# A change to a kernel

A Trainium2 kernel in Tile for eight cores. Each change is traced through the code before it is run; then its result is given, and at the end why.

## The inputs

From the reference program:

~~~python
kernel_name = 'mk_conv_preact_d2_conv_nchw384_25aa02'
def setup_float32(seed: int = 0):
    np.random.seed(seed)
    _w = jnp.asarray
    def _rec_inputs():
        import jax
        import jax.numpy as jnp
        _gk = jax.random.key(0)
        x = -0.0001538 + 1 * jax.random.normal(jax.random.fold_in(_gk, 1), (4, 384, 64, 64), jnp.float32)
        return x
    x = _rec_inputs()
    def _L0_conv_setup():
        import jax, jax.numpy as jnp
        import numpy as np
        DIM = 384
        D_STATE = 16
        D_CONV = 4
        EXPAND = 2
        D_INNER = EXPAND * DIM
        DT_RANK = DIM // 16
        B_SZ, H_SP, W_SP = (4, 64, 64)
        def _silu(v):
            return v * jax.nn.sigmoid(v)
        key = jax.random.key(0)
        ks = jax.random.split(key, 12)
        s = lambda k, shape, scale: jax.random.normal(k, shape, dtype=jnp.float32) * scale
        x = jax.random.normal(ks[0], (B_SZ, DIM, H_SP, W_SP), dtype=jnp.float32)
        inputs = {'x': x, 'ln_w': jnp.ones((DIM,), jnp.float32), 'ln_b': jnp.zeros((DIM,), jnp.float32), 'in_proj_w': s(ks[1], (2 * D_INNER, DIM), DIM ** (-0.5)), 'conv_w': s(ks[2], (D_INNER, 1, D_CONV), D_CONV ** (-0.5)), 'conv_b': s(ks[3], (D_INNER,), 0.02), 'x_proj_w': s(ks[4], (DT_RANK + 2 * D_STATE, D_INNER), D_INNER ** (-0.5)), 'dt_w': s(ks[5], (D_INNER, DT_RANK), DT_RANK ** (-0.5)), 'dt_b': s(ks[6], (D_INNER,), 0.5) - 4.0, 'A_log': jnp.log(jnp.broadcast_to(jnp.arange(1, D_STATE + 1, dtype=jnp.float32), (D_INNER, D_STATE))), 'D': jnp.ones((D_INNER,), jnp.float32), 'out_proj_w': s(ks[7], (DIM, D_INNER), D_INNER ** (-0.5))}
        return inputs
    _L0_conv_all = _L0_conv_setup()
    _L0_conv_in = {k: v for k, v in _L0_conv_all.items() if k in ('ln_w', 'ln_b', 'in_proj_w', 'conv_w', 'conv_b', 'x_proj_w', 'dt_w', 'dt_b', 'A_log', 'D', 'out_proj_w', )}
    del _L0_conv_all
    def _L1_conv_setup():
        import jax, jax.numpy as jnp
        import numpy as np
        K, P, S, HEADS = (3, 1, 2, 12)
        key = jax.random.key(0)
        ks = jax.random.split(key, 6)
        B, C, H, W = (8, 384, 64, 64)
        k4h = K ** 4 * HEADS
        return {'x': jax.random.normal(ks[0], (B, C, H, W), jnp.float32), 'attn_w': jax.random.normal(ks[1], (k4h, C), jnp.float32) * 0.02, 'attn_b': jnp.zeros((k4h,), jnp.float32), 'conv_w': jax.random.normal(ks[2], (K * K * C, C), jnp.float32) * np.sqrt(2.0 / (K * K * C)), 'proj_w': jax.random.normal(ks[3], (C, C), jnp.float32) * 0.02, 'proj_b': jnp.zeros((C,), jnp.float32)}
    _L1_conv_all = _L1_conv_setup()
    _L1_conv_in = {k: v for k, v in _L1_conv_all.items() if k in ('attn_w', 'attn_b', 'conv_w', 'proj_w', 'proj_b', )}
    del _L1_conv_all
    return {
        "x": x,
        "L0_conv_ln_w": _L0_conv_in["ln_w"],
        "L0_conv_ln_b": _L0_conv_in["ln_b"],
        "L0_conv_in_proj_w": _L0_conv_in["in_proj_w"],
        "L0_conv_conv_w": _L0_conv_in["conv_w"],
        "L0_conv_conv_b": _L0_conv_in["conv_b"],
        "L0_conv_x_proj_w": _L0_conv_in["x_proj_w"],
        "L0_conv_dt_w": _L0_conv_in["dt_w"],
        "L0_conv_dt_b": _L0_conv_in["dt_b"],
        "L0_conv_A_log": _L0_conv_in["A_log"],
        "L0_conv_D": _L0_conv_in["D"],
        "L0_conv_out_proj_w": _L0_conv_in["out_proj_w"],
        "L1_conv_attn_w": _L1_conv_in["attn_w"],
        "L1_conv_attn_b": _L1_conv_in["attn_b"],
        "L1_conv_conv_w": _L1_conv_in["conv_w"],
        "L1_conv_proj_w": _L1_conv_in["proj_w"],
        "L1_conv_proj_b": _L1_conv_in["proj_b"],
    }
def setup_inputs():
    return {k: jnp.asarray(v).astype(jnp.bfloat16) for k, v in setup_float32(0).items()}
~~~

## The kernel

This version passes the check below. Parts that the changes do not touch are left out, as marked.

~~~python
import numpy as np
import concourse.bass as bass
from concourse import mybir
from concourse.replica_groups import get_cc_xor_peer_info
BF = mybir.dt.bfloat16
F32 = mybir.dt.float32
ALU = mybir.AluOpType
ACT = mybir.ActivationFunctionType
AX = mybir.AxisListType
ET = mybir.EngineType
T = 512
NCH = 8
NS = 16
# ... lines 14 to 24 left out
def _bf16(a):
    import ml_dtypes
    return np.asarray(a, dtype=np.float32).astype(ml_dtypes.bfloat16)
def kernel(tc, ins, outs):
    nc = tc.nc
    out = outs[0]
    sync = nc.sync
# ... lines 32 to 38 stand in the diff
    flag[1, :, 1] = 1.0
    flag[0, :, 2] = 1.0
    flag[1, :8, 2] = 1.0
    flag_d = nc.inline_tensor(flag, name="flagc")
    xin = ins["x"][0].rearrange("(t p) h w -> t p (h w)", p=128)
    R_d = [nc.dram_tensor(f"red{k}", [128, 8, 3 * T], BF, kind="Internal") for k in range(NCH)]
    D_d = [nc.dram_tensor(f"bdiag{h}", [128, 4, 128, 8], BF, kind="Internal") for h in range(2)]
# ... lines 46 to 53 left out
    imask_d = nc.inline_tensor(im, name="imaskc")
    v_d = nc.dram_tensor("v_d", [544, 9, 384], BF, kind="Internal")
    at_d = nc.dram_tensor("at_d", [544, 9, 108], BF, kind="Internal")
    X1_d = nc.dram_tensor("x1pad", [384, 68 * 64], BF, kind="Internal")
    with tc.sbuf_pool(name="keep", bufs=1) as keep:
        ident = keep.tile([128, 128], BF, name="ident")
        ones_row = keep.tile([1, 128], BF, name="ones_row")
        V.memset(ones_row[:], 1.0)
        onesm = keep.tile([128, 128], BF, name="onesm")
# ... lines 63 to 69 stand in the diff
        hflat = hbuf[:].rearrange("p a f -> p (a f)")
        convT = hflat[:, 0:10368].rearrange("p (t k o) -> p t k o", t=3, k=9)
        attnT = hflat[:, 10752:13668].rearrange("p (t o) -> p t o", t=3)
        projT = hflat[:, 13668:14820].rearrange("p (t o) -> p t o", t=3)
        xf = hflat[:, 14848:21568].rearrange("p (t r w) -> p t r w", t=3, r=35)
# ... lines 75 to 89 stand in the diff
            V.tensor_tensor(var[:], g[:, :, 1], var[:], ALU.subtract)
            V.tensor_scalar(var[:], var[:], 0.0, 1e-5, ALU.max, ALU.add)
            S.activation(var[:], var[:], ACT.Sqrt)
            V.reciprocal(s, var[:])
            V.scalar_tensor_tensor(b, g[:, :, 0], -1.0, s, ALU.mult, ALU.mult)
        with tc.sbuf_pool(name="mw", bufs=1) as mw, tc.sbuf_pool(name="ma", bufs=2) as ma, \
                tc.psum_pool(name="psm", bufs=2) as psm:
# ... lines 97 to 108 left out
            sb1 = mw.tile([128, 6], F32, name="sb1")
# ... lines 110 to 117 left out
            def ln_stats(psum, tb0, tb1):
                n = tb1 - tb0
                lp = psum.tile([128, 512], F32, name="m")
                for tb in range(tb0, tb1):
                    sl = slice(128 * tb, 128 * tb + 128)
                    o = 6 * (tb - tb0)
                    for kt in range(3):
                        PE.matmul(lp[:, o:o + 4], xall[:, kt, sl], coef[:, kt, 0:2, :].rearrange("p a b -> p (a b)"),
                                  start=(kt == 0), stop=(kt == 2))
                    for kt in range(3):
                        PE.matmul(lp[:, o + 4:o + 6], xsq[:, kt, sl], coef[:, kt, 2, :], start=(kt == 0), stop=(kt == 2))
                v = lp[:, 0:6 * n].rearrange("p (t c) -> p t c", c=6)
                m_, q_, w_ = lnsum[:, 0, tb0:tb1], lnsum[:, 1, tb0:tb1], lnvar[:, tb0:tb1]
                V.tensor_reduce(m_, v[:, :, 0:2], axis=AX.X, op=ALU.add)
                V.tensor_reduce(q_, v[:, :, 2:6], axis=AX.X, op=ALU.add)
                V.tensor_scalar(m_, m_, bsum[:, 0:1], 1.0 / 384.0, ALU.add, ALU.mult)
                V.tensor_scalar(q_, q_, bsum[:, 1:2], 1.0 / 384.0, ALU.add, ALU.mult)
                V.tensor_tensor(w_, m_, m_, ALU.mult)
                V.tensor_tensor(w_, q_, w_, ALU.subtract)
                V.tensor_scalar(w_, w_, 0.0, 1e-5, ALU.max, ALU.add)
                S.activation(w_, w_, ACT.Sqrt)
                V.reciprocal(w_, w_)
                V.tensor_copy(rstd[:, tb0:tb1], w_)
            with tc.sbuf_pool(name="pw", bufs=1) as pw, tc.psum_pool(name="pps", bufs=4) as pps:
                wn = pw.tile([128, 6, 384], BF, name="wn")
                xpn = pw.tile([56, 384], BF, name="xpn")
                cwn = pw.tile([128, 3, 4], BF, name="cwn")
                cbn = pw.tile([128, 3], BF, name="cbn")
                lnw = pw.tile([128, 3], BF, name="lnw")
                lnb = pw.tile([128, 3], BF, name="lnb")
                dtn = pw.tile([128, 3, 24], BF, name="dtn")
                dtbn = pw.tile([128, 3], BF, name="dtbn")
                aln = pw.tile([128, 3, NS], BF, name="aln")
                dn = pw.tile([128, 3], BF, name="dn")
                on = pw.tile([128, 3, 384], BF, name="on")
# ... lines 153 to 158 left out
                S.dma_start(out=ident[:], in_=ident_d[:, :])
# ... lines 160 to 162 left out
                for i, off in enumerate((hb * 384, 768 + hb * 384)):
# ... lines 164 to 167 left out
                S.dma_start(out=lnw[:], in_=ins["L0_conv_ln_w"].rearrange("(t p) -> p t", p=128))
                S.dma_start(out=lnb[:], in_=ins["L0_conv_ln_b"].rearrange("(t p) -> p t", p=128))
                S.dma_start(out=gmask[:], in_=gmask_d[:, :, :].rearrange("t p c -> p t c"))
# ... lines 171 to 178 left out
                sync.dma_start(out=flags[:], in_=flag_d[bass.ds(hb, 1), :, :].rearrange("a p f -> p (a f)"))
                st1 = pw.tile([128, 3, 2, 2], F32, name="st1")
                junk = pw.tile([128, 2048], BF, name="junk")
                for i, (ct, q) in enumerate(pieces_):
                    sl = slice(2048 * q, 2048 * q + 2048)
                    V.tensor_scalar(junk[:], xall[:, ct, sl], 1.0, 0.0, ALU.mult, ALU.add, accum_out=st1[:, ct, 0, q:q + 1])
                    if i == 2:
                        V.scalar_tensor_tensor(xsq[:, ct, sl], xall[:, ct, sl], 1.0, xall[:, ct, sl], ALU.mult, ALU.mult,
# ... lines 187 to 193 stand in the diff
                V.tensor_tensor(cf[:, :, 2], sb1[:, 0:3], sb1[:, 0:3], ALU.mult)
                V.tensor_copy(coef[:, :, :, 0], cf[:])
                V.tensor_tensor(coef[:, :, :, 1], cf[:], coef[:, :, :, 0], ALU.subtract)
                bb = pw.tile([128, 3, 2], F32, name="bb")
                V.tensor_copy(bb[:, :, 0], sb1[:, 3:6])
                V.tensor_tensor(bb[:, :, 1], sb1[:, 3:6], sb1[:, 3:6], ALU.mult)
                bp_ = pps.tile([128, 512], F32, name="m")
                for ct in range(3):
                    PE.matmul(bp_[:, 0:2], onesf[:], bb[:, ct, :], start=(ct == 0), stop=(ct == 2))
                V.tensor_copy(bsum[:], bp_[:, 0:2])
                ln_stats(pps, 0, 4)
                lnw32 = pw.tile([128, 3], F32, name="lnw32")
                V.tensor_copy(lnw32[:], lnw[:])
                wT = pw.tile([128, 3, 768], BF, name="wT")
                wS = pw.tile([128, 3, 768], BF, name="wS")
                for ct in range(3):
                    tp = pps.tile([128, 1024], BF, name="m")
                    for et in range(6):
                        PE.transpose(tp[:, 128 * et:128 * et + 128], wn[:, et, 128 * ct:128 * ct + 128], ident[:])
                    V.tensor_copy(wT[:, ct, :], tp[:, 0:768])
                    V.tensor_scalar(wS[:, ct, :], wT[:, ct, :], lnw32[:, ct:ct + 1], None, ALU.mult)
                wbp = pps.tile([128, 512], F32, name="m")
                for et in range(6):
                    for ct in range(3):
                        PE.matmul(wbp[:, et:et + 1], wT[:, ct, 128 * et:128 * et + 128], lnb[:, ct:ct + 1],
                                  start=(ct == 0), stop=(ct == 2))
                V.tensor_copy(wb[:], wbp[:, 0:6])
                for e0 in range(0, 768, 384):
                    cm = pps.tile([128, 512], F32, name="m")
                    for ct in range(3):
                        PE.matmul(cm[:, 0:384], onesm[:], wS[:, ct, e0:e0 + 384], start=(ct == 0), stop=(ct == 2))
                    for ct in range(3):
                        V.scalar_tensor_tensor(inT[:, ct, e0:e0 + 384], cm[:, 0:384], -1.0 / 384.0, wS[:, ct, e0:e0 + 384],
                                               ALU.mult, ALU.add)
                V.tensor_scalar(fident[:], ident[:], flags[:, 0:1], None, ALU.mult)
                tp = pps.tile([128, 1024], BF, name="m")
                for i in range(3):
                    PE.transpose(tp[:, 64 * i:64 * i + 56], xpn[:, 128 * i:128 * i + 128], ident[0:56, 0:56])
                V.tensor_copy(xpT[:], tp[:, 0:192].rearrange("p (a b) -> p a b", b=64)[:, :, 0:56])
                cw32 = pw.tile([128, 3, 4], F32, name="cw32")
# ... lines 234 to 236 left out
                for i in range(3):
                    for k in range(4):
                        V.tensor_scalar(cdiag[:, i, k, :], ident[:], cw32[:, i, k:k + 1], None, ALU.mult)
                tp = pps.tile([128, 1024], BF, name="m")
                for j in range(3):
                    PE.transpose(tp[0:24, 128 * j:128 * j + 128], dtn[:, j, :], ident[:])
                V.tensor_copy(dtT[:], tp[0:24, 0:384])
                S.activation(aneg[:], aln[:], ACT.Exp)
                V.tensor_scalar(aneg[:], aneg[:], -1.0, None, ALU.mult)
                V.tensor_copy(anegT[:], aneg[:].rearrange("p j n -> p n j"))
                zd = pw.tile([128, 4096], BF, name="zd")
# ... lines 248 to 253 left out
                d32 = pw.tile([128, 3], F32, name="d32")
                V.tensor_copy(d32[:], dn[:])
                for j in range(3):
                    V.tensor_scalar(ddiag[:, j, :], ident[:], d32[:, j:j + 1], None, ALU.mult)
                for j in range(3):
                    tp = pps.tile([128, 1024], BF, name="m")
                    for ct in range(3):
                        PE.transpose(tp[:, 128 * ct:128 * ct + 128], on[:, ct, 128 * j:128 * j + 128], ident[:])
                    V.tensor_copy(outT[:, j, :], tp[:, 0:384])
            with (
                tc.sbuf_pool(name="ms", bufs=1) as ms,
                tc.psum_pool(name="psb", bufs=3) as psb,
                tc.psum_pool(name="psy", bufs=1) as psy,
            ):
# ... lines 268 to 270 left out
                SL = 3 * NS
# ... lines 272 to 275 left out
                def weight_pieces():
# ... lines 277 to 279 left out
                    for k in range(9):
                        for ot in range(3):
                            r0 = 384 * k + 128 * ot
                            yield ins["L1_conv_conv_w"][r0:r0 + 128, :], 128, convT_d[k, :, :, 128 * ot:128 * ot + 128], 1.0
# ... lines 284 to 288 left out
                def weight_load():
                    nxt = next(pieces, None)
                    if nxt is not None:
                        src, rows, dst, scale = nxt
                        t = ma.tile([128, 384], BF, name="wload")
                        sync.dma_start(out=t[0:rows, :], in_=src)
                        loaded.append((t, rows, dst, scale))
                def weight_piece():
                    if loaded:
                        t, rows, dst, scale = loaded.pop(0)
                        tp = psm.tile([128, 1024], BF, name="m")
                        for ct in range(3):
                            PE.transpose(tp[:, 128 * ct:128 * ct + rows], t[0:rows, 128 * ct:128 * ct + 128], ident[0:rows, 0:rows])
                        def evac():
                            w = ma.tile([128, 3, 128], BF, name="wst")
                            S.mul(w[:, :, 0:rows], tp[:, 0:384].rearrange("p (a b) -> p a b", b=128)[:, :, 0:rows], scale)
                            sync.dma_start(out=dst, in_=w[:, :, 0:rows])
                        later.append(evac)
                    weight_load()
                def carry(kc, g0, g1):
                    V.tensor_tensor(state[kc]["cy"][:, g0:g1], state[kc]["a0"][:].rearrange("p n j -> p (n j)")[:, g0:g1],
                                    hbuf[:, g0:g1, T - 1], ALU.mult)
                def load_xo(kc):
                    if kc < NCH:
                        state[kc]["xo"] = ma.tile([128, 3, T], BF, name="xo", bufs=3)
                        sync.dma_start(out=state[kc]["xo"][:], in_=xin[:, :, T * kc:T * kc + T].rearrange("t p f -> p t f"))
                def feed(kc):
                    d = state[kc]
                    items = []
                    def load():
# ... lines 319 to 327 left out
                        def evac():
                            d["rb"] = ma.tile([128, T], BF, name="rb", bufs=1)
# ... lines 330 to 381 left out
                    def xswap():
                        inc = pc.remote_dma_broadcast_einops(
                            X_d[kc][:, :, :], d["xd"][:], remote_sem=pc.sems[NCH + kc], repeat="R p f -> S p R f")
                        pc.wait_inc(pc.sems[NCH + kc], inc, acquire=[X_d[kc][:, :, :]])
# ... lines 386 to 392 left out
                    def btrans():
# ... lines 394 to 396 left out
                        def evac():
                            bt = ma.tile([128, 4, NS], BF, name="bt")
                            S.copy(bt[:], bp[:, 0:256].rearrange("p (a b) -> p a b", b=64)[:, :, 24:40])
                            d["cb"], d["D"] = [], []
                            for h in range(2):
# ... lines 402 to 404 left out
                                D = ma.tile([128, 4, 128, 8], BF, name="D", bufs=3)
                                sync.dma_start(out=D[:], in_=v)
                                d["D"].append(D)
                                for c2 in (2 * h, 2 * h + 1):
                                    cb = ma.tile([128, 4, T], BF, name="cb", bufs=5)
                                    sync.dma_start(out=cb[:], in_=C_d[kc][4 * c2:4 * c2 + 4, :].unsqueeze(0).to_broadcast([128, 4, T]))
                                    d["cb"].append(cb)
                        later.append(evac)
                    items.append((30, btrans))
                    def delta(j):
                        p = psm.tile([128, 512], F32, name="m")
                        PE.matmul(p[:], dtT[:, 128 * j:128 * j + 128], d["xd"][0:24, :], start=True, stop=True)
                        def evac():
                            if j == 0:
                                d["dt"] = ma.tile([128, 3, T], BF, name="dt")
                            S.activation(d["dt"][:, j, :], p[:], ACT.Softplus, bias=dtb[:, j:j + 1])
# ... lines 421 to 423 left out
                    def mulu():
                        d["u"] = ma.tile([128, 3, T], BF, name="u", bufs=1)
                        V.tensor_tensor(d["u"][:], d["dt"][:], d["xc"][:], ALU.mult)
                    items.append((38, mulu))
                    def decay():
                        d["a0"] = ma.tile([128, NS, 3], F32, name="a0")
                        V.tensor_tensor(d["a0"][:], anegT[:], d["dt"][:, :, 0].unsqueeze(1).to_broadcast([128, NS, 3]), ALU.mult)
                        later.append(lambda: S.activation(d["a0"][:], d["a0"][:], ACT.Exp))
# ... lines 432 to 435 left out
                    def utrans(tb):
                        if tb == 0:
                            d["uT"] = ma.tile([128, 4, 384], BF, name="uT")
                        tp = psm.tile([128, 1024], BF, name="m")
                        for a in range(2):
                            for j in range(3):
                                PE.transpose(tp[:, 384 * a + 128 * j:384 * a + 128 * j + 128],
                                             d["u"][:, j, 128 * (tb + a):128 * (tb + a) + 128], ident[:])
                        later.append(lambda: S.copy(d["uT"][:, tb:tb + 2, :].rearrange("p a b -> p (a b)"), tp[:, 0:768]))
# ... lines 445 to 454 left out
                def finish(k):
# ... lines 456 to 458 left out
                    def gated(j):
                        d["yg"][j] = ms.tile([128, T], BF, name=f"yg{j}")
                        V.tensor_tensor(d["yg"][j][:], d["y"][j][:], d["sz"][j][:], ALU.mult)
                    for j in range(3):
                        items.append((j + 2, lambda j=j: gated(j)))
                    def outproj(ct):
                        if ct == 0:
                            d["po"] = ms.tile([128, 3, T], BF, name="po")
                        p = psm.tile([128, 512], F32, name="m")
                        for j in range(3):
                            PE.matmul(p[:], outT[:, j, 128 * ct:128 * ct + 128], d["yg"][j][:], start=(j == 0), stop=False)
                        PE.matmul(p[:], fident[:], d["xo"][:, ct, :], start=False, stop=True)
                        later.append(lambda: S.copy(d["po"][:, ct, :], p[:]))
# ... lines 472 to 474 left out
                    def exchange():
                        inc = pc.remote_dma_broadcast_einops(
                            R_d[k][:, :, :], d["po"][:].rearrange("p t f -> p (t f)"),
                            remote_sem=pc.sems[k], repeat="R p f -> S p R f")
                        pc.wait_inc(pc.sems[k], inc, acquire=[R_d[k][:, :, :]])
                        d["xs"] = ms.tile([128, 3, T], BF, name="xs")
                        sync.dma_start(out=d["xs"][:], in_=R_d[k][:, bass.ds((pid // 2) * 2 + (1 - hb), 1), :].rearrange("p a (t f) -> p (a t) f", t=3))
                    items.append((11, exchange))
                    def combine(ct):
                        G.tensor_tensor(d["xs"][:, ct, :], d["xs"][:, ct, :], d["po"][:, ct, :], ALU.add)
# ... lines 485 to 489 left out
                    def stats(ct):
                        V.bn_stats(st2[:, ct, k, :], d["xs"][:, ct, :])
# ... lines 492 to 494 left out
                NG = SL * NCH
# ... lines 496 to 499 left out
                def emit_exp(g):
                    d, k, n, j = loc(g)
                    a = ms.tile([128, T], F32, name="a", bufs=LA + 1)
                    S.activation(a[:], d["dt"][:, j, :], ACT.Exp, scale=aneg[:, j, n:n + 1])
                    at_[g] = a
                def emit_b(g):
                    if g >= NG:
# ... lines 507 to 510 left out
                    for i, tb in enumerate(tbs):
                        PE.matmul(bp[:, 128 * tb:128 * tb + 128], d["uT"][:, tb, 128 * j:128 * j + 128],
                                  d["D"][n // 8][:, tb, :, n % 8], start=True, stop=(k == 0 or i != len(tbs) - 4))
                        if k and i == len(tbs) - 4:
                            PE.matmul(bp[:, 0:1], ident[:], d["cy"][:, 3 * n + j:3 * n + j + 1], start=False, stop=True)
                    bt_[g] = bp
                def emit_scan(g):
                    d, k, n, j = loc(g)
# ... lines 519 to 525 stand in the diff
                        return
                    d, k, n, j = loc(g)
                    if n == 0:
                        d.setdefault("y", [None] * 3)[j] = psy.tile([128, 512], F32, name=f"y{j}")
                        PE.matmul(d["y"][j][:], ddiag[:, j, :], d["xc"][:, j, :], start=True, stop=False)
                    PE.matmul(d["y"][j][:], ident[:], hct.pop(g)[:], start=False, stop=(n == NS - 1))
                def flush():
                    todo = list(later)
# ... lines 534 to 536 left out
                pr7 = ms.tile([128, 3, T], BF, name="pr7")
                def preload(s):
                    x1v = X1_d.rearrange("(t p) f -> p t f", p=128)
                    if s == 26:
                        for k in range(9):
                            sync.dma_start(out=convT[:, :, k, :], in_=convT_d[k])
                    if s == 35:
# ... lines 544 to 546 left out
                        abf = ab[0:1].rearrange("p a b -> p (a b)")
                        sync.dma_start(out=abf[:, 0:972], in_=ins["L1_conv_attn_b"].rearrange("(o f) -> o f", o=1))
                        pb = ma.tile([128, NS, 3], BF, name="pb", bufs=1)
                        sync.dma_start(out=pb[:, 0, :], in_=ins["L1_conv_proj_b"].rearrange("(t p) -> p t", p=128))
                        sync.dma_start(out=imask[:], in_=imask_d[:, :])
                        state[7]["ab"] = abf, pb
                        state[7]["xe"] = ma.tile([128, 3, T], BF, name="xr", bufs=1)
# ... lines 554 to 560 stand in the diff
                    if s == 47:
                        for r0, r1 in ((0, 25), (33, 35)):
                            sync.dma_start(out=xf[:, :, r0:r1, :].rearrange("p t r w -> p t (r w)"),
                                           in_=x1v[:, :, bass.ds(hb * 2048 + 64 * r0, 64 * (r1 - r0))])
                def last_outproj():
                    d = state[NCH - 1]
                    d["po"] = ms.tile([128, 3, T], BF, name="po")
                    ps = [psm.tile([128, 512], F32, name="m") for _ in range(2)]
                    for ct in range(2):
                        PE.matmul(ps[ct][:], fident[:], d["xo"][:, ct, :], start=True, stop=False)
                    yg = []
                    for g in range(NG - YL, NG - 3):
                        emit_y(g)
                    for j in range(3):
                        emit_y(NG - 3 + j)
                        yg.append(ms.tile([128, T], BF, name=f"yg{j}"))
                        V.tensor_tensor(yg[j][:], d["y"][j][:], d["sz"][j][:], ALU.mult)
                        if j == 1:
                            ps.append(psb.tile([128, 512], F32, name="b"))
                            PE.matmul(ps[2][:], fident[:], d["xo"][:, 2, :], start=True, stop=False)
                            for ct in range(3):
                                PE.matmul(ps[ct][:], outT[:, 0, 128 * ct:128 * ct + 128], yg[0][:], start=False, stop=False)
                            for ct in range(3):
                                PE.matmul(ps[ct][:], outT[:, 1, 128 * ct:128 * ct + 128], yg[1][:], start=False, stop=False)
                    for ct in range(3):
                        PE.matmul(ps[ct][:], outT[:, 2, 128 * ct:128 * ct + 128], yg[2][:], start=False, stop=True)
                    dummy = ms.tile([128, 1], F32, name="dummy")
                    S.activation(dummy[:], onesf[:, 0:1], ACT.Sqrt)
                    S.copy(d["po"][:, 0, :], ps[0][:])
                    V.tensor_copy(d["po"][:, 1, :], ps[1][:])
                    S.copy(d["po"][:, 2, :], ps[2][:])
                def last_exchange():
                    d = state[NCH - 1]
                    total = None
                    for arm in tc.SwitchCoreId([ET.Pool], n=128):
                        peer = get_cc_xor_peer_info(arm.logical, 1)
                        n = bin(peer.peer_dma_mask).count("1")
                        assert total in (None, n)
                        total = n
                        pc.remote_dma(pr7[:].rearrange("p t f -> p (t f)"), d["po"][:].rearrange("p t f -> p (t f)"),
                                      remote_sem=pc.sems[NCH - 1], pid=peer.peer_pid, routing_id=peer.peer_routing_id,
                                      dma_engine_mask=peer.peer_dma_mask)
                    pc.wait_inc(pc.sems[NCH - 1], total, acquire=[pr7[:]])
                    po = d["po"]
                    for ct in range(3):
# ... lines 606 to 613 stand in the diff
                    gates = [it for it in first if it[0] in (16, 18, 20)]
                    first = [it for it in first if it[0] not in (16, 18, 20)]
                    for s, f in first:
                        f()
                        flush()
                        if s == 19:
                            for _, g_ in gates:
                                g_()
                                flush()
                            ln_stats(psm, 4, 32)
# ... lines 624 to 630 left out
                    for k in range(NCH):
                        items = (finish(k - 1) if k else []) + (feed(k + 1) if k + 1 < NCH else [])
                        for s in range(SL):
                            g = SL * k + s
                            want = min(g + LA, NG - 1)
# ... lines 636 to 645 left out
                            for s_, f in items:
                                if s_ == s:
                                    f()
                            if k == NCH - 1:
                                preload(s)
                    last_outproj()
                  last_exchange()
# ... lines 653 to 686 stand in the diff
                tc.psum_pool(name="psv", bufs=2) as psv,
                tc.psum_pool(name="pso", bufs=2) as pso,
                tc.psum_pool(name="psq", bufs=2) as psq,
            ):
                scale = float(32 ** -0.5)
                def vconv(tl):
                    r0, nr = 4 * tl, (4 if tl < 4 else 1)
                    m = 32 * nr
                    vt = lwk.tile([128, 9, 384], BF, name="vt", bufs=1)
                    for q in range(9):
# ... lines 697 to 706 stand in the diff
                            S.copy(vt[0:m, q, :], p[0:m, 0:384])
                    sync.dma_start(out=v_d[128 * tl:128 * tl + m], in_=vt[0:m])
                def attn(tl):
                    p0 = 128 * tl
                    m = min(128, 544 - p0)
                    lg = psl.tile([128, 1024], F32, name="lg")
                    for a, b in ((0, 512), (512, 972)):
                        for ct in range(3):
                            PE.matmul(lg[0:m, a:b], pf[:, ct, p0:p0 + m], attnT[:, ct, a:b], start=(ct == 0), stop=False)
                        PE.matmul(lg[0:m, a:b], ones_row[:, 0:m], attnb[:, a:b], start=False, stop=True)
                    mx = lwk.tile([128, 108], F32, name="mx")
                    V.tensor_reduce(mx[0:m, :], lg[0:m, 0:972].rearrange("p (q h) -> p h q", q=9), axis=AX.X, op=ALU.max)
                    sb = lwk.tile([128, 9, 108], F32, name="sb", bufs=1)
                    V.tensor_tensor(sb[0:m], lg[0:m, 0:972].rearrange("p (q h) -> p q h", q=9),
                                    mx[0:m, :].unsqueeze(1).to_broadcast([m, 9, 108]), ALU.subtract)
                    ex = lwk.tile([128, 9, 108], BF, name="ex", bufs=1)
                    S.activation(ex[0:m], sb[0:m], ACT.Exp, scale=scale)
                    sm = lwk.tile([128, 108], F32, name="sm")
                    V.tensor_reduce(sm[0:m, :], ex[0:m].rearrange("p q h -> p h q"), axis=AX.X, op=ALU.add)
                    rc = lwk.tile([128, 108], F32, name="rc")
                    V.reciprocal(rc[0:m, :], sm[0:m, :])
                    if tl == 4:
                        V.tensor_scalar(rc[0:m, :], rc[0:m, :], flags[0:m, 2:3], None, ALU.mult)
                    rcb = lwk.tile([128, 108], BF, name="rcb")
                    V.tensor_copy(rcb[0:m, :], rc[0:m, :])
                    at = lwk.tile([128, 9, 108], BF, name="at")
                    V.tensor_tensor(at[0:m], ex[0:m], rcb[0:m, :].unsqueeze(1).to_broadcast([m, 9, 108]), ALU.mult)
                    S.dma_start(out=at_d[p0:p0 + m], in_=at[0:m])
                def regroup(tl):
                    vg = lwk.tile([128, 9, 384], BF, name="vg")
                    ag = lwk.tile([128, 9, 108], BF, name="ag")
                    q0 = 126 * tl
                    if tl == 4:
                        V.memset(ag[:, 2, :], 0.0)
                    for dst, src, eng in ((ag, at_d, S), (vg, v_d, sync)):
                        ng, rem = (9, 0) if tl < 4 else (2, 12)
                        eng.dma_start(out=dst[0:126, 0:ng, :],
                                      in_=src[q0:q0 + 14 * ng].rearrange("(g i) q f -> (i q) g f", i=14))
                        if rem:
                            eng.dma_start(out=dst[0:9 * rem, ng, :],
                                          in_=src[q0 + 14 * ng:q0 + 14 * ng + rem].rearrange("i q f -> (i q) f"))
                    return vg, ag
                def mix(tl, vg, ag):
                    ng = 9 if tl < 4 else 3
                    for g0_, g1_ in ((0, 5), (5, 9)):
# ... lines 752 to 755 left out
                        bd = lwk.tile([128, 14, 5, 108], BF, name="bd", bufs=1)
                        for i in range(14):
                            if i % 4 == 3:
                                S.activation(bd[0:126, i, 0:w, :], ag[0:126, g0_:g1_, :], ACT.Copy, scale=imask[0:126, i:i + 1])
                            else:
                                V.tensor_scalar(bd[0:126, i, 0:w, :], ag[0:126, g0_:g1_, :], imask[0:126, i:i + 1], None, ALU.mult)
                        for gg in range(g0_, g1_):
                            g0 = 126 * tl + 14 * gg
                            np_ = min(14, 544 - g0)
                            op = pso.tile([128, 3, 128], F32, name="o")
                            for h in range(HEADS):
                                hr = 32 * (h % 4)
                                PE.matmul(op[hr:hr + 32, h // 4, 0:9 * np_], vg[0:9 * np_, gg, 32 * h:32 * h + 32],
                                          bd[0:9 * np_, 0:np_, gg - g0_, 9 * h:9 * h + 9], start=True, stop=True,
                                          tile_position=(0, hr), skip_group_check=True)
# ... lines 771 to 777 stand in the diff
                        mms = []
                        for ki in (1, 2, 0):
                            for kj in (1, 2, 0):
                                for ct in range(3):
                                    ms_ = m0 + (1 if ki == 0 else 0)
                                    rhs = o_all[:, ct, 3 * ki + kj, 32 * ms_:32 * ms_ + 128].rearrange("p (r w) -> p r w", w=32)
                                    ra = 0 if ki == 1 else 1
                                    if kj == 1:
                                        dst = p[:, ra:8:2, 0:64:2]
                                    elif kj == 2:
                                        dst = p[:, ra:8:2, 1:64:2]
                                    else:
                                        rhs = rhs[:, :, 1:32]
                                        dst = p[:, ra:8:2, 1:62:2]
                                    mms.append((dst, projT[:, ct, 128 * ot:128 * ot + 128], rhs))
                        for n_, (o_, l_, r_) in enumerate(mms):
                            PE.matmul(o_, l_, r_, start=(n_ == 0), stop=(n_ == len(mms) - 1), skip_group_check=True)
# ... lines 795 to 821 stand in the diff
                for tl in range(5):
                    if tl < 4:
                        attn(tl + 1)
                        vconv(tl + 1)
                    nxt = regroup(tl + 1) if tl < 4 else None
                    mix(tl, *pend)
# ... lines 828 to 830 left out
~~~

## The check

Each version is built for the chip and then run in the instruction-level simulator with its race detector on. The run must end, and the outputs must be finite and agree with the reference within bounds. A version can fail by a data race, a semaphore race, a deadlock, NaN or inf, wrong values, a read of memory that it has not written, or a refusal by the build. The simulator fills memory that was never written with NaN and refuses most reads of bytes that still belong to an earlier tile. Tile gives a tile its slot at its first write; tiles of one tag take their slots in the order in which the code first writes them, while other ready work may be reordered; a deadlock over slots is found when the kernel is built. The race detector takes semaphore waits and drains, with what follows from them, as order. Queue order serves between TensorE's matmuls and transposes, except in the row-tile case below; on another engine it does not order a compute instruction's write after an earlier compute instruction's read, whatever the distance. It also counts as data races, when nothing orders them, two engines on one PSUM bank and 32-partition quadrant, reads included; two matmuls from different row tiles of one tiling mode into one bank and quadrant; and two Pool instructions in which different Q7 cores both read or both write the same 16 partitions, the cores being counted from each operand's start partition. A wait on an engine's compute instruction covers its earlier compute instructions. Most reads of SBUF or PSUM bytes last written under another tensor's name are refused, padding included.

## Change 1, to the kernel above

~~~diff
--- before.py
+++ after.py
@@ -32,7 +32,7 @@
     V, S, G, PE = nc.vector, nc.scalar, nc.gpsimd, nc.tensor
     c = np.arange(384)
     gm = (c[:, None] // 12 == c[None, :] // 12).astype(np.float32)
-    gmask_d = nc.inline_tensor(gm.reshape(3, 128, 384), name="gmask")
+    gmask_d = nc.inline_tensor(_bf16(gm.reshape(3, 128, 384)), name="gmask")
     ident_d = nc.inline_tensor(_bf16(np.eye(128)), name="identc")
     flag = np.zeros((2, 128, 4), np.float32)
     flag[0, :, 0] = 1.0
@@ -63,7 +63,7 @@
         V.memset(onesm[:], 1.0)
         onesf = keep.tile([128, 128], F32, name="onesf")
         V.memset(onesf[:], 1.0)
-        gmask = keep.tile([128, 3, 384], F32, name="gmask")
+        gmask = keep.tile([128, 3, 384], BF, name="gmask")
         flags = keep.tile([128, 4], F32, name="flags")
         st2 = keep.tile([128, 3, NCH, 6], F32, name="st2")
         hbuf = keep.tile([128, 48, 512], BF, name="hbuf")
@@ -75,15 +75,28 @@
         attnb = keep.tile([1, 972], BF, name="attnb")
         projb32 = keep.tile([128, 3], F32, name="projb32")
         imask = keep.tile([128, 14], F32, name="imask")
-        def gn_coeffs(pool, psum, e, nq, inv, s, b, tag):
+        mv2 = keep.tile([128, 3, 2], F32, name="mv2")
+        e2 = keep.tile([128, 3, 2, 1], F32, name="e2")
+        s2 = keep.tile([128, 3], F32, name="s2")
+        b2 = keep.tile([128, 3], F32, name="b2")
+        def gn_sums(pool, psum, e, nq, tag):
+            es = pool.tile([128, 3, 2, 3, nq], BF, name=f"es_{tag}")
+            er = pool.tile([128, 3, 2, nq], F32, name=f"er_{tag}")
+            V.tensor_copy(es[:, :, :, 0, :], e)
+            V.tensor_tensor(er[:], e, es[:, :, :, 0, :], ALU.subtract)
+            V.tensor_copy(es[:, :, :, 1, :], er[:])
+            V.tensor_tensor(es[:, :, :, 2, :], er[:], es[:, :, :, 1, :], ALU.subtract)
             gp = psum.tile([128, 512], F32, name="m")
-            w = 2 * nq
+            w = 6 * nq
             for ct in range(3):
-                for kt in range(3):
+                kts = [kt for kt in range(3) if abs(kt - ct) < 2]
+                for kt in kts:
                     PE.matmul(gp[:, w * ct:w * ct + w], gmask[:, kt, 128 * ct:128 * ct + 128],
-                              e[:, kt].rearrange("p a b -> p (a b)"), start=(kt == 0), stop=(kt == 2))
+                              es[:, kt].rearrange("p a s b -> p (a s b)"), start=(kt == kts[0]), stop=(kt == kts[-1]))
+            return gp
+        def gn_coeffs(pool, gp, nq, inv, s, b, tag):
             g = pool.tile([128, 3, 2], F32, name=f"g_{tag}")
-            V.tensor_reduce(g[:], gp[:, 0:3 * w].rearrange("p (c a b) -> p c a b", c=3, a=2), axis=AX.X, op=ALU.add)
+            V.tensor_reduce(g[:], gp[:, 0:18 * nq].rearrange("p (c a b) -> p c a b", c=3, a=2), axis=AX.X, op=ALU.add)
             V.tensor_scalar(g[:], g[:], inv, None, ALU.mult)
             var = pool.tile([128, 3], F32, name=f"var_{tag}")
             V.tensor_tensor(var[:], g[:, :, 0], g[:, :, 0], ALU.mult)
@@ -187,7 +200,7 @@
                                                accum_out=st1[:, ct, 1, q:q + 1])
                     else:
                         S.activation(xsq[:, ct, sl], xall[:, ct, sl], ACT.Square, accum_out=st1[:, ct, 1, q:q + 1])
-                gn_coeffs(pw, pps, st1, 2, 1.0 / (12 * 4096), sb1[:, 0:3], sb1[:, 3:6], "l0")
+                gn_coeffs(pw, gn_sums(pw, pps, st1[:], 2, "l0"), 2, 1.0 / (12 * 4096), sb1[:, 0:3], sb1[:, 3:6], "l0")
                 cf = pw.tile([128, 3, 3], F32, name="cf")
                 V.tensor_copy(cf[:, :, 0], sb1[:, 0:3])
                 V.scalar_tensor_tensor(cf[:, :, 1], sb1[:, 0:3], 2.0, sb1[:, 3:6], ALU.mult, ALU.mult)
@@ -519,7 +532,7 @@
                     h = hs[j][n]
                     V.tensor_tensor_scan(h, at_.pop(g)[:], bt_.pop(g)[:], 0.0, ALU.mult, ALU.add)
                     hc = ms.tile([128, T], BF, name="hc", bufs=6)
-                    (V if g == NG - 1 else G).tensor_tensor(hc[:], h, d["cb"][n // 4][:, n % 4, :], ALU.mult)
+                    (V if g in (NG - 1, NG - 3, NG - 5) else G).tensor_tensor(hc[:], h, d["cb"][n // 4][:, n % 4, :], ALU.mult)
                     hct[g] = hc
                 def emit_y(g):
                     if g < 0:
@@ -554,7 +567,7 @@
                         sync.dma_start(out=state[7]["xe"][:], in_=x1v[:, :, 25 * 64:33 * 64])
                     if s == 42:
                         abf, pb = state[7]["ab"]
-                        G.tensor_copy(attnb[:].rearrange("o (q h) -> o q h", q=9), abf[:, 0:972].rearrange("o (h q) -> o q h", q=9))
+                        S.copy(attnb[:].rearrange("o (q h) -> o q h", q=9), abf[:, 0:972].rearrange("o (h q) -> o q h", q=9))
                         V.tensor_copy(projb32[:], pb[:, 0, :])
                         later.append(lambda: S.mul(state[7]["xe"][:].rearrange("p t f -> p (t f)"),
                                                    state[7]["xe"][:].rearrange("p t f -> p (t f)"), flags[:, 0:1]))
@@ -606,8 +619,15 @@
                         V.tensor_tensor(po[:, ct, :], po[:, ct, :], pr7[:, ct, :], ALU.add)
                         V.bn_stats(st2[:, ct, NCH - 1, :], po[:, ct, :])
                     for ct in range(3):
+                        V.bn_aggr(mv2[:, ct, :], st2[:, ct, :, :].rearrange("p a b -> p (a b)"))
+                    V.tensor_tensor(e2[:, :, 1, 0], mv2[:, :, 0], mv2[:, :, 0], ALU.mult)
+                    V.tensor_tensor(e2[:, :, 1, 0], e2[:, :, 1, 0], mv2[:, :, 1], ALU.add)
+                    V.tensor_copy(e2[:, :, 0, 0], mv2[:, :, 0])
+                    gp = gn_sums(ms, psm, e2[:], 1, "l1")
+                    for ct in range(3):
                         V.scalar_tensor_tensor(xf[:, ct, 25:33, :].rearrange("p r w -> p (r w)"), po[:, ct, :], flags[:, 1:2],
                                                d["xe"][:, ct, :], ALU.mult, ALU.add)
+                    gn_coeffs(ms, gp, 1, 1.0 / 12.0, s2[:], b2[:], "l1")
                 with tc.collective(replica_groups=[list(range(8))], shared_outs=[r_[:, :, :] for r_ in R_d[0:7] + X_d] + [pr7[:]], sems=2 * NCH) as pc:
                   with tc.manual_schedule(engines={ET.Activation, ET.PE, ET.DVE, ET.Pool}):
                     first = feed(0)
@@ -653,34 +673,32 @@
         with (
             tc.sbuf_pool(name="la", bufs=1) as la, tc.sbuf_pool(name="lw", bufs=2) as lwk,
         ):
-            xn = la.tile([128, 3, 35, 66], BF, name="xn")
+            xk = [la.tile([128, 3, 35 * 32], BF, name=f"xk{kj}") for kj in range(3)]
+            xkr = [t_[:].rearrange("p t (r w) -> p t r w", w=32) for t_ in xk]
             o_all = la.tile([128, 3, 9, 544], BF, name="o_all")
             pooled = la.tile([128, 3, 17, 32], BF, name="pooled")
-            G.memset(xn[:, :, :, 0], 0.0)
-            G.memset(xn[:, :, :, 65], 0.0)
-            mv2 = la.tile([128, 3, 2], F32, name="mv2")
-            for ct in range(3):
-                V.bn_aggr(mv2[:, ct, :], st2[:, ct, :, :].rearrange("p a b -> p (a b)"))
-            e2 = la.tile([128, 3, 2, 1], F32, name="e2")
-            V.tensor_tensor(e2[:, :, 1, 0], mv2[:, :, 0], mv2[:, :, 0], ALU.mult)
-            V.tensor_tensor(e2[:, :, 1, 0], e2[:, :, 1, 0], mv2[:, :, 1], ALU.add)
-            V.tensor_copy(e2[:, :, 0, 0], mv2[:, :, 0])
-            s2 = la.tile([128, 3], F32, name="s2")
-            b2 = la.tile([128, 3], F32, name="b2")
-            with tc.psum_pool(name="lps0", bufs=2) as lps0:
-                gn_coeffs(la, lps0, e2, 1, 1.0 / 12.0, s2[:], b2[:], "l1")
-            for r0, r1 in ((0, 9), (9, 35)):
+            G.memset(xkr[0][:, :, :, 0], 0.0)
+            for part, (spans, a0, a1) in enumerate(((((0, 0, 5), (1, 0, 4)), 0, 4), (((0, 5, 18), (1, 4, 17)), 4, 17))):
                 for ct in range(3):
-                    V.tensor_scalar(xn[:, ct, r0:r1, 1:65], xf[:, ct, r0:r1, :], s2[:, ct:ct + 1], b2[:, ct:ct + 1],
-                                    ALU.mult, ALU.add)
-                if r0 == 0:
-                    V.tensor_scalar(xn[:, :, 0, :], xn[:, :, 0, :], flags[:, 1:2], None, ALU.mult)
-                a0, a1 = (0, 4) if r0 == 0 else (4, 17)
-                for ct in range(3):
-                    t1 = lwk.tile([128, 13, 64], BF, name="t1")
-                    V.tensor_tensor(t1[:, 0:a1 - a0, :], xn[:, ct, 1 + 2 * a0:1 + 2 * a1:2, 1:65],
-                                    xn[:, ct, 2 + 2 * a0:2 + 2 * a1 - 1:2, 1:65], ALU.add)
-                    V.tensor_tensor(pooled[:, ct, a0:a1, :], t1[:, 0:a1 - a0, 0:64:2], t1[:, 0:a1 - a0, 1:64:2], ALU.add)
+                    for pr, q0, q1 in spans:
+                        src = xf[:, ct, 2 * q0 + pr:2 * q1 + pr - 1:2, :]
+                        o = 18 * pr
+                        V.tensor_scalar(xkr[1][:, ct, o + q0:o + q1, :], src[:, :, 0:63:2], s2[:, ct:ct + 1], b2[:, ct:ct + 1],
+                                        ALU.mult, ALU.add)
+                        S.activation(xkr[2][:, ct, o + q0:o + q1, :], src[:, :, 1:64:2], ACT.Identity,
+                                     scale=s2[:, ct:ct + 1], bias=b2[:, ct:ct + 1])
+                if part == 0:
+                    for kj in (1, 2):
+                        V.tensor_scalar(xkr[kj][:, :, 0, :], xkr[kj][:, :, 0, :], flags[:, 1:2], None, ALU.mult)
+                for pr, q0, q1 in spans:
+                    o = 18 * pr
+                    (G if part else V).tensor_copy(xkr[0][:, :, o + q0:o + q1, 1:32], xkr[2][:, :, o + q0:o + q1, 0:31])
+                w0, w1 = 32 * a0, 32 * a1
+                t1 = lwk.tile([128, 3, 416], BF, name="t1")
+                t2 = lwk.tile([128, 3, 416], BF, name="t2")
+                V.tensor_tensor(t1[:, :, 0:w1 - w0], xk[1][:, :, 576 + w0:576 + w1], xk[1][:, :, 32 + w0:32 + w1], ALU.add)
+                V.tensor_tensor(t2[:, :, 0:w1 - w0], xk[2][:, :, 576 + w0:576 + w1], xk[2][:, :, 32 + w0:32 + w1], ALU.add)
+                V.tensor_tensor(pooled[:, :, a0:a1, :].rearrange("p t r w -> p t (r w)"), t1[:, :, 0:w1 - w0], t2[:, :, 0:w1 - w0], ALU.add)
             pf = pooled[:].rearrange("p t r w -> p t (r w)")
             with (
                 tc.psum_pool(name="psl", bufs=1) as psl,
@@ -697,10 +715,9 @@
                         ki, kj = q // 3, q % 3
                         p = psv.tile([128, 512], F32, name="v")
                         for ct in range(3):
-                            for r in range(nr):
-                                PE.matmul(p[32 * r:32 * r + 32, 0:384], xn[:, ct, 2 * (r0 + r) + ki, kj:kj + 63:2],
-                                          convT[:, ct, q, :], start=(ct == 0), stop=(ct == 2),
-                                          tile_position=(0, 32 * r), skip_group_check=True)
+                            o_ = 32 * (18 * (ki % 2) + r0 + ki // 2)
+                            PE.matmul(p[0:m, 0:384], xk[kj][:, ct, o_:o_ + m],
+                                      convT[:, ct, q, :], start=(ct == 0), stop=(ct == 2))
                         if q % 2:
                             V.tensor_copy(vt[0:m, q, :], p[0:m, 0:384])
                         else:
@@ -771,7 +788,8 @@
                             src = op[:, :, 0:9 * np_].rearrange("c t (i p) -> c t p i", p=9)
                             S.copy(o_all[:, :, :, g0:g0 + np_], src)
                 def project(rb):
-                    fin = lwk.tile([128, 3, 512], BF, name="fin")
+                    gat = lwk.tile([128, 8, 1536], BF, name="gat")
+                    fin = gat[:, 0, :].rearrange("p (t f) -> p t f", t=3)
                     m0 = 4 * rb
                     for ot in range(3):
                         p = psq.tile([128, 8, 64], F32, name="q")
@@ -795,27 +813,24 @@
                         V.scalar_tensor_tensor(fin[:, ot, :], p[:].rearrange("p r w -> p (r w)"), projb32[:, ot:ot + 1],
                                                xf[:, ot, 1 + 8 * rb:9 + 8 * rb, :].rearrange("p r w -> p (r w)"),
                                                ALU.add, ALU.add)
-                    gat = lwk.tile([128, 7, 1536], BF, name="gat")
-                    with tc.collective(replica_groups=[list(range(8))], shared_outs=[gat[:]], sems=2) as cc:
+                    with tc.collective(replica_groups=[list(range(8))], shared_outs=[gat[:, 1:8, :]], sems=2) as cc:
                         passed = cc.remote_sem_update_broadcast(cc.sems[1]).ins
-                        for arm in tc.SwitchCoreId([ET.Pool, ET.SP], n=128):
+                        for arm in tc.SwitchCoreId([ET.Pool], n=128):
                             r = arm.logical % 8
                             if r:
                                 peer = get_cc_xor_peer_info(arm.logical, r)
-                                cc.remote_dma(gat[:, r - 1, :], fin[:].rearrange("p t f -> p (t f)"), remote_sem=cc.sems[0],
+                                cc.remote_dma(gat[:, r, :], gat[:, 0, :], remote_sem=cc.sems[0],
                                               pid=peer.peer_pid, routing_id=peer.peer_routing_id,
                                               dma_engine_mask=peer.peer_dma_mask)
                                 continue
                             total = sum(bin(get_cc_xor_peer_info(arm.logical + q, q).peer_dma_mask).count("1") for q in range(1, 8))
-                            cc.wait_inc(cc.sems[0], total, acquire=[gat[:]])
+                            cc.wait_inc(cc.sems[0], total, acquire=[gat[:, 1:8, :]])
                             for b in range(4):
-                                for hh in range(2):
-                                    r0 = 32 * hh + 8 * rb
-                                    slot = 2 * b + hh
-                                    src = gat[:, slot - 1, :].rearrange("p (t f) -> p t f", t=3) if slot else fin[:]
-                                    sync.dma_start(out=out[b, :, r0:r0 + 8, :].rearrange("(t p) h w -> p t (h w)", p=128),
-                                                   in_=src)
-                        cc.wait_inc(cc.sems[1], passed.remote_sem_inc(), acquire=[gat[:]])
+                                src = gat[:, 2 * b:2 * b + 2, :].rearrange("p a (t f) -> p a t f", t=3)
+                                for t_ in range(3):
+                                    dst = out[b, 128 * t_:128 * t_ + 128].rearrange("p (a h) w -> p a (h w)", a=2)
+                                    G.dma_start(out=dst[:, :, 512 * rb:512 * rb + 512], in_=src[:, :, t_, :])
+                        cc.wait_inc(cc.sems[1], passed.remote_sem_inc(), acquire=[gat[:, 1:8, :]])
                 attn(0)
                 vconv(0)
                 pend = regroup(0)
~~~

### Trace

1. The diff, hunk by hunk.
 - `gmask_d` and the `gmask` tile go from F32 to BF (4608 to 2304 bytes per partition).
 - `mv2`, `e2`, `s2`, `b2` move into `keep`. `gn_coeffs` splits into `gn_sums` (new `es_`, `er_`, PSUM tag `m`) and a remainder.
 - The l0 call uses both halves.
 - The `hc` product moves to VectorE for `NG - 3` and `NG - 5` too.
 - `attnb` is filled by ScalarE instead of GpSimd.
 - `last_exchange` now does `bn_aggr` and `gn_sums` on `psm`, then `gn_coeffs`.
 - `xn` becomes three `xk` tiles; `t1` grows, `t2` is new; `lps0` goes.
 - `vconv` does one matmul per `ct`.
 - `fin` becomes `gat[:, 0, :]`; the output DMAs move from `sync` to `G`, and the switch covers Pool only.

2. `gmask`. `S.dma_start(out=gmask[:], in_=gmask_d...)` now copies BF to BF, so an ACT-issued DMA needs no cast. Ones and zeros are exact in BF.

3. `gn_sums`. For l0, `nq` = 2: `es` is [128,3,2,3,2], `w` = 12, and `gp` holds columns 0 to 35 of one bank. The reduction reads `18 * nq` = 36 columns as c=3, a=2, b=6. For l1, `nq` = 1 gives 18 columns, b=3. Does dropping `kt` with |kt-ct| = 2 lose a group? Channel 127 is in group 10 (120 to 131), and channel 255 in group 21 (252 to 263); no group reaches from tile 0 to tile 2. Three successive BF terms carry roughly 24 bits of `e`. Starts and stops follow `kts[0]` and `kts[-1]`, and the three column groups run one after another, so a later `start` clears bits only of finished sums. Sound.

4. `hc` on VectorE. With `bufs=6`, the tile is written by the chosen engine and read by `emit_y` through `hct`. The operands `h` and `cb` are in SBUF, legal on either engine, and the cross-engine dependency on PE is Tile's to generate. The matching form for `NG - 1` differs only in index.

5. `attnb` on ScalarE. The input `abf` is one SBUF partition written by the `sync` DMA at s == 35; the output has the same 972 elements. Legal.

6. `last_exchange`. Is `st2` complete before `bn_aggr`? The last `V.bn_stats(st2[:, ct, NCH - 1, :], ...)` precedes it on the same tile, and Tile tracks that dependency. `e2` has both columns written before `gn_sums(ms, psm, e2[:], 1, "l1")`. `psm` is still open there, as the call sits inside the `mw`/`psm` block. `s2`, `b2` are in `keep`, so they outlive that block. No unwritten bytes.

7. `xk` layout. Source row 2q+pr goes to row 18*pr+q. Part 0: pr 0 takes `0:9:2` (5 rows, q 0 to 4), pr 1 takes `1:8:2` (4 rows). Part 1: `10:35:2` gives 13 rows and `9:34:2` gives 13. Rows total 18+17 = 35. Columns: `0:63:2` and `1:64:2` give 32 each; `xk[0]` takes columns 0 to 30 of `xk[2]` at 1 to 31, with column 0 zeroed by the memset. Row 0 is masked in `xk[1]` and `xk[2]` before the copy into `xk[0]`. All elements are written.

8. Pooling. Row 1+2a is at 576+32a, row 2+2a at 32+32a. Part 0 needs q up to 4, present after part 0; part 1 needs q up to 17, present. `w1-w0` is 128 and then 416, within `t1`, `t2`.

9. `vconv`. For tl 0, ki 2: `o_` = 32, reading rows q 1 to 4. For a middle tl = 2, ki 1: `o_` = 32*(18+8) = 832, up to 960. For tl 4, ki 2: `o_` = 32*17 = 544, up to 576. For tl 4, ki 1: 32*34 = 1088, up to 1120, the tile's end. Output `p[0:m, 0:384]` has m = 128 or 32, one bank, and the row-strip tile positions are gone.

10. `project`. `fin` is a view of 1536 elements, written by VectorE and sent from `gat[:, 0, :]`. Remote destinations `gat[:, r, :]`, r 1 to 7, match `shared_outs=[gat[:, 1:8, :]]`. The r == 0 arm waits on `cc.sems[0]` before its DMAs. Slot 2b+a goes to rows 32a + 8rb: `512 * rb` is 8*rb rows of 64. For rb = 3, b = 3: columns 1536 to 2047 of each half. Shapes [128,2,512] agree. A Pool-issued plain DMA is legal. Did the SP arm carry a wait now lost? SP's only work in the arms was those DMAs, and Pool now waits and issues in one stream. Closed.

11. SBUF in the last phase. `mw`, `ma`, `pw`, `ms` are closed, leaving `keep`, `la`, `lw`, whose printed tiles can be added; a left-out line could only add to the sum.
 `keep`: 256*3 + `onesf` 512 + `gmask` 2304 + `flags` 16 + `st2` 576 + `hbuf` 49152 + `attnb` 1944 + `projb32` 12 + `imask` 56 + 72 for `mv2`, `e2`, `s2`, `b2` = 55412.
 `la`: `xk` 3*6720 = 20160, `o_all` 29376, `pooled` 3264 = 52800.
 `lw` with two slots unless stated: `vt` 6912 (1), `mx` 864, `sb` 3888 (1), `ex` 1944 (1), `sm` 864, `rc` 864, `rcb` 432, `at` 3888, `vg` 13824, `ag` 3888, `bd` 15120 (1), `gat` 2*24576 = 49152, `t1` 2*2496 = 4992, `t2` 4992 = 111624.
 Total 55412 + 52800 + 111624 = 219836 bytes.

12. Against the limit. The Trainium skill's SBUF page gives 224 KiB active per partition and about 208 KiB usable (212992 bytes) after the DMA-descriptor scratch. The sum exceeds that by 6844 bytes. The count must agree with the passing version: `gmask` +2304, `xk` replaced by `xn` 13860 (-6300), `t1` 3328 with no `t2` (-6656), and 36 more for `g_l1` and `var_l1` in `la`. `fin` 6144 plus `gat` 43008 equals the new `gat`. That is 219836 + 2304 - 6300 - 6656 + 36 = 209220, which fits with 3772 to spare. The change adds 10616 and crosses.

13. Could slots overlap to save space? `t1`, `t2` live only in the normalising loop, but they are tags of `lw`, which stays open through `project`, and a tag owns its `bufs` slots. No shared tag joins them to `gat` or `bd`. The one doubt is whether the builder's limit is exactly the 208 KiB figure.

14. Weighing. Arithmetic, indices and waits all close; the riskiest new access, the Pool DMA of `gat`, is closed by the `cc.wait_inc(cc.sems[0], total, ...)` before it. The space overrun would be met at build time on every schedule, ahead of any run. The forecast is a refusal for lack of SBUF.

Verdict before the run: the build refuses it (chance of passing: 32 in 100).

### Result

The version was refused by the build.

~~~text
ValueError: Not enough space for pool "lw" with 109.1875 kb per partition, max_allocated=0 in MemoryType.SB. There was 102.0625 kb per partition left
Pool allocated at kernel.py:760
~~~

## Trying a fix

Steps 11 and 12 found it: padding each slot to 32 bytes turns step 11's 111624 bytes for `lw` into the message's 109.1875 kb (111808), against 102.0625 left (104512). The excess is 7296 bytes. `t1` and `t2` hold 9984; `o_all` is idle until `mix`, so it can host them.

~~~diff
--- before.py
+++ after.py
@@ -695,6 +695,6 @@
                     (G if part else V).tensor_copy(xkr[0][:, :, o + q0:o + q1, 1:32], xkr[2][:, :, o + q0:o + q1, 0:31])
                 w0, w1 = 32 * a0, 32 * a1
-                t1 = lwk.tile([128, 3, 416], BF, name="t1")
-                t2 = lwk.tile([128, 3, 416], BF, name="t2")
+                t1 = o_all[:, :, 2 * part, 0:416]
+                t2 = o_all[:, :, 2 * part + 1, 0:416]
                 V.tensor_tensor(t1[:, :, 0:w1 - w0], xk[1][:, :, 576 + w0:576 + w1], xk[1][:, :, 32 + w0:32 + w1], ALU.add)
                 V.tensor_tensor(t2[:, :, 0:w1 - w0], xk[2][:, :, 576 + w0:576 + w1], xk[2][:, :, 32 + w0:32 + w1], ALU.add)
~~~

Without the two tags `lw` needs 101824 bytes, 2688 below what is left. The four views use planes 0 to 3 of `o_all`, 416 of 544 columns, all rewritten by `mix` before `project` reads them. Its writes follow the pooling, which `attn` needs. New is the earlier first write of `o_all` over closed pools. The remaining risk is a fault in the new exchange or the `xk` code that the refusal hid. Chance of passing: 82 in 100.

The patched version passed the check.

The run confirms that the build accepts the patched version and that its outputs pass; it was not run on a chip. It cures the overrun. "Its writes follow the pooling, which `attn` needs" is false for part 1: `attn(0)` reads columns 0 to 127, all part 0. Early `mix` writes may now wait for part 1's sums, which change 1 did not ask for. That `mix` rewrites each column before `project` reads it rests on the call of `project`, in lines left out; the passing kernel needs the same order. By the same count, a pool for `t1` and `t2`, closed before `lw` opens, would also fit; it was not run.

## Why change 1 failed

The pool `lw` stays open until the end of the kernel, and each of its tags holds its own slots throughout, used or not. The deciding rule, pool size against the space left, comes from the message. Before the change the smaller `t1`, the absence of `t2` and the smaller `xn` in place of the three `xk` tiles kept the last phase inside it.

On a chip. The build refuses this version, so no program exists and nothing reaches a chip.

The trace in hindsight. The forecast was right, by the real cause: steps 11 to 13 decided it. Recounted, 55412, 52800 and 111624 hold unpadded, as do 219836 and the 209220 of the passing kernel. The overrun that the message shows is 7296 bytes where the trace, unpadded and against 208 KiB, had 6844.

Step 10 is false at "The r == 0 arm waits on `cc.sems[0]` before its DMAs" and at "Pool now waits and issues in one stream": `cc.wait_inc` by default executes nothing and holds no engine. The Pool DMAs wait because they read `gat`, which `acquire=[gat[:, 1:8, :]]` names. Step 14's "closed by the `cc.wait_inc(...)` before it" holds only through that `acquire`, not through a wait that `cc.wait_inc` itself executes.

The result settles step 13's doubt as far as it matters: what the builder had left for `lw` was too little. The allowance for left-out tiles in step 11 was not needed for `lw`.

To carry over. When a change adds or enlarges tiles in any pool, add up every tag times its slots, padded, beside the other open pools, and count the passing version the same way to see how little was spare.
